# A change to a kernel

A Trainium2 kernel in raw Bass for eight cores. Each change is traced through the code before it is run; then its result is given, and at the end why.

## The inputs

From the reference program:

~~~python
kernel_name = 'mk_dlrm_tower_d1_rec_r8_51d1a9'
~~~

The reference program's inputs, by name, type and shape, before any split over the cores:

~~~text
dense_ctx: float32 [512, 16]
ids: int32 [512, 8]
tbl_0: float32 [1250, 1024]
tbl_1: float32 [1250, 1024]
tbl_2: float32 [1250, 1024]
tbl_3: float32 [1250, 1024]
tbl_4: float32 [12500, 1024]
tbl_5: float32 [1250, 1024]
tbl_6: float32 [1250, 1024]
tbl_7: float32 [1250, 1024]
W_top1: float32 [1040, 512]
b_top1: float32 [512]
W_top2: float32 [512, 256]
b_top2: float32 [256]
W_top3: float32 [256, 1]
L0_rec_Wn1: float32 [1024, 1024]
L0_rec_bn1: float32 [1024]
L0_rec_Wn2: float32 [1024, 1024]
L0_rec_bn2: float32 [1024]
L0_rec_Wa1: float32 [2048, 1024]
L0_rec_ba1: float32 [1024]
L0_rec_Wa2: float32 [1024, 1024]
L0_rec_ba2: float32 [1024]
L0_rec_Wo1: float32 [2048, 1024]
L0_rec_bo1: float32 [1024]
L0_rec_Wo2: float32 [1024, 1024]
L0_rec_bo2: float32 [1024]
L0_rec_not_idx: int32 [2]
L0_rec_and_pairs: int32 [2, 2]
L0_rec_or_pairs: int32 [1, 2]
~~~

## The kernel

This version passes the check below.

~~~python
from contextlib import ExitStack
import concourse.bass as bass
from concourse import mybir
ALU = mybir.AluOpType
ACT = mybir.ActivationFunctionType
AX = mybir.AxisListType
F32 = mybir.dt.float32
F32R = mybir.dt.float32r
I32 = mybir.dt.int32
CORES = 8
P = 128
R = 512 // CORES
H = 1024
KT = H // P
KH = KT // 2
NF = 8
NPAIR = 6
NG = NF // 2
NE = NF + 2
D1, D2, DC = 512, 256, 16
BANK = 512
SQ = 32
HALVES = ((0, KH), (KH, KH))
QUARTERS = ((0, KH), (KT, KH), (KH, KH), (KT + KH, KH))
def by_rows(layer, parts):
    return [(layer, k, n, c, BANK) for k, n in parts for c in (0, BANK)]
UNITS = (by_rows("n1", HALVES) + by_rows("n2", HALVES) + by_rows("a1", QUARTERS) + by_rows("o1", QUARTERS[:3])
         + [("o1", 12, 2, 0, BANK), ("o1", 12, 2, BANK, BANK), ("o1", 14, 2, 0, BANK), ("o1", 14, 2, BANK, BANK),
            ("a2", 0, 2, 0, BANK), ("a2", 2, 2, 0, BANK), ("a2", 4, 2, 0, BANK), ("a2", 6, 2, 0, BANK),
            ("o2", 0, 2, 0, BANK), ("o2", 2, 2, 0, BANK), ("o2", 4, 2, 0, BANK), ("o2", 6, 2, 0, BANK),
            ("a2", 0, 2, BANK, BANK), ("t1", 0, 2, 0, D1), ("a2", 2, 2, BANK, BANK), ("t1", 2, 2, 0, D1),
            ("a2", 4, 2, BANK, BANK), ("a2", 6, 2, BANK, BANK), ("o2", 0, 4, BANK, BANK // 2), ("o2", 4, 4, BANK, BANK // 2),
            ("o2", 0, 4, BANK + BANK // 2, BANK // 2), ("o2", 4, 2, BANK + BANK // 2, BANK // 2), ("o2", 6, 2, BANK + BANK // 2, BANK // 2), ("t1", 4, 2, 0, D1),
            ("t1", 6, 1, 0, D1), ("t1", 7, 1, 0, D1), ("t2", 0, 2, 0, D2), ("t2", 2, 2, 0, D2)])
N_UNIT = len(UNITS)
FIRST = {name: [v[0] for v in UNITS].index(name) for name in ("n1", "n2", "a1", "o1", "a2", "o2", "t1", "t2")}
U_N1, U_N2, U_A1, U_O1, U_A2, U_O2, U_T1, U_T2 = FIRST.values()
SPLIT = [u for u in range(N_UNIT) if UNITS[u][0] not in ("t1", "t2")]
Z_PARTS = ((0, 4), (4, 2), (6, 2))
UNIT = KHUNIT = KH * BANK
RAW_COLUMNS = 9 * UNIT
HI_COLUMNS = 4 * UNIT
IN_FLIGHT = 16
TOP_AT = 20
def unit(layer, row, column):
    return [v[0:2] + v[3:4] for v in UNITS].index((layer, row, column))
U_Z = (unit("o2", 6, 0), unit("o2", 4, BANK), unit("o2", 6, BANK + BANK // 2))
def split_no(u):
    return SPLIT.index(u)
def unit_columns(u):
    return UNITS[u][2] * UNITS[u][4]
def ring_places(units, columns):
    at, after, head = {}, {}, 0
    for u in units:
        n = unit_columns(u)
        if head + n > columns:
            head = 0
        at[u] = head
        after[u] = max([v + 1 for v in at if v != u and at[v] < head + n and head < at[v] + unit_columns(v)], default=0)
        head += n
    return at, after
RAW_AT, RAW_AFTER = ring_places(range(N_UNIT), RAW_COLUMNS)
HI_AT, HI_AFTER = ring_places(SPLIT, HI_COLUMNS)
B_N1, B_N2, B_A1, B_O1, B_A2, B_O2 = range(6)
SEL_N1, SEL_N2, SEL_A1, SEL_O1, SEL_Z = range(5)
N_SEL = 5
N_BIAS = 6
EK = 2 * N_BIAS
X_W = H
X_TIMES = X_W
X_LESS = X_TIMES + 2 * N_SEL
X_COLS = X_LESS + 1
TOP_K = DC + 1
T_1, T_IN = 0, D1
T_COLS = T_IN + R
I_IDS = 0
I_OFFS = I_IDS + NG
I_FIELD = I_OFFS + NG
I_MINE = I_FIELD + NF
I_COLS = I_MINE + 1
C_IDENT, C_SUM = 0, P
C_FIELD_NO = C_SUM + R
C_SECOND = C_FIELD_NO + NF
C_W3 = C_SECOND + 1
C_B2 = C_W3 + D2 // P
C_COLS = C_B2 + D2 // P
WARM_UP = 36
def program(nc, table, ints, consts, extras, top, stream, out):
    V = table.shape[0]
    with ExitStack() as ctx:
        used = [(nc.sbuf_base + 63) // 64 * 64]
        def place(name, shape, dt, at=None):
            size = 4
            for n in shape[1:]:
                size *= n
            if at is None:
                at = used[0]
                used[0] += (size + 31) // 32 * 32
            return nc.alloc_sbuf_tensor_at(name, shape, dt, offset=at)
        def area(size):
            at = used[0]
            used[0] += size
            return at
        at_ring = area(RAW_COLUMNS * 4)
        w_raw = place("w_raw", [P, RAW_COLUMNS], F32, at_ring)
        w_lo = place("w_lo", [P, RAW_COLUMNS], F32R, at_ring)
        w_hi = place("w_hi", [P, HI_COLUMNS], F32R)
        at_x, at_hid = area(2 * H * 4), area(2 * H * 4)
        x = place("x", [P, 2, KT, P], F32R, at_x)
        hid = place("hid", [P, 2, KT, P], F32R, at_hid)
        and1 = [place("and_first", [P, 2, KT, P], F32R, at_x), place("and_second", [P, 2, KT, P], F32R, at_hid)]
        at_rows = [area(H * 4) for _ in range(NG)]
        e_rows = [place(f"e_rows{g}", [P, H], F32, at_rows[g]) for g in range(NG)]
        rest = e_rows[0]
        or1 = place("or1", [P, 2, KT, 2, R], F32R)
        entries = place("entries", [P, KT, NE, R], F32)
        rows_a = place("rows_a", [P, H], F32)
        rows_b = place("rows_b", [P, H], F32, at_rows[2])
        t_rows = place("t_rows", [P, H], F32)
        at_st = area(3 * KT * 2 * R * 4)
        and2 = place("and2", [P, KT, 2, R], F32R, at_st)
        or2 = place("or2", [P, KT, 2, R], F32R, at_st + KT * 2 * R * 4)
        z = place("z", [P, KT, R], F32, at_st + 2 * KT * 2 * R * 4)
        extras_raw = place("extras_raw", [EK, X_COLS], F32, at_st)
        top_sb = place("top_sb", [TOP_K, T_COLS], F32)
        h1 = place("h1", [P, D1 // P, R], F32)
        h2 = place("h2", [P, D2 // P, R], F32)
        ex_hi = place("ex_hi", [EK, X_W], F32R)
        ex = place("ex", [EK, X_W], F32R)
        sel = place("sel", [EK, N_SEL, P], F32R)
        con = place("con", [P, C_COLS], F32)
        y_row = place("y_row", [1, R], F32)
        ints_i = place("ints_i", [P, I_COLS], I32)
        ints_f = place("ints_f", [P, I_COLS], F32)
        e_idx = place("e_idx", [P, NG], I32)
        slot_n0 = place("slot_n0", [P, NPAIR], F32)
        slot_n1 = place("slot_n1", [P, NPAIR], F32)
        slot_in = place("slot_in", [P, NPAIR], F32)
        slot_up = place("slot_up", [P, NPAIR], F32)
        slot_add = place("slot_add", [P, NPAIR], F32)
        slot_no = place("slot_no", [P, NPAIR], F32)
        slot_entry = place("slot_entry", [P, NPAIR], I32)
        slot_is = place("slot_is", [P, NPAIR, NF], F32)
        is_n0 = place("is_n0", [P, NF], F32)
        is_n1 = place("is_n1", [P, NF], F32)
        in_not = place("in_not", [P, NF], F32)
        paired = place("paired", [P, NF], F32)
        unpaired = place("unpaired", [P, NF], F32)
        n_paired = place("n_paired", [P, 1], F32)
        count = place("count", [P, 1], F32)
        inv_count = place("inv_count", [P, 1], F32)
        used_up = place("used_up", [P, NF], F32)
        alone = place("alone", [P, NF], F32)
        w_rest = place("w_rest", [P, NG], F32)
        is_mine = place("is_mine", [P, NF], F32)
        t_pick = place("t_pick", [P, NF], F32)
        t_sum = place("t_sum", [P, 1], F32)
        same = place("same", [P, 1], F32)
        again = place("again", [P, 1], F32)
        t_once = place("t_once", [P, 1], F32)
        w_t = place("w_t", [P, 1], F32)
        nc.sbuf_tensor("fence", [P, used[0] - nc.sbuf_base], mybir.dt.uint8).__enter__()
        acc = [ctx.enter_context(nc.psum_tensor(f"acc{i}", [P, H], F32)) for i in range(2)]
        tps = [ctx.enter_context(nc.psum_tensor(f"tps{i}", [P, KT, P], F32)) for i in range(2)]
        def halved(h):
            return slice(h * KH, (h + 1) * KH)
        sums = [[t[:, h * KH:h * KH + KH // 2, :].rearrange("p k (j b) -> p (k j) b", j=2) for h in range(2)] for t in tps]
        h1_ps = [tps[1][:, f // 2 * KH, f % 2 * R:f % 2 * R + R] for f in range(D1 // P)]
        z_ps = [acc[0][:, 0:BANK], acc[0][:, BANK:BANK + BANK // 2], acc[1][:, 0:BANK // 2]]
        z_tps = [tps[0][:, 0:2, :].rearrange("p k (j b) -> p (k j) b", j=2), tps[0][:, KH, :].rearrange("p (k b) -> p k b", k=2),
                 tps[0][:, 2, :].rearrange("p (k b) -> p k b", k=2)]
        h2_ps = [acc[1 - f][:, BANK:BANK + R] for f in range(D2 // P)]
        y_ps = acc[1][0:1, BANK // 2:BANK // 2 + R]
        ident = con[:, C_IDENT:C_IDENT + P]
        half_sum = con[:, C_SUM:C_SUM + R]
        field_no = con[:, C_FIELD_NO:C_FIELD_NO + NF]
        pair_fields = ints_f[:, I_FIELD + 2:I_FIELD + NF]
        n0, n1 = ints_f[:, I_FIELD:I_FIELD + 1], ints_f[:, I_FIELD + 1:I_FIELD + 2]
        def sem(name):
            return ctx.enter_context(nc.semaphore(name))
        ints_in, consts_in, top_in = sem("ints_in"), sem("consts_in"), sem("top_in")
        extras_in = sem("extras_in")
        raw_in = [sem(f"raw_in{i}") for i in range(IN_FLIGHT)]
        hi_set, lo_set, unit_used = sem("hi_set"), sem("lo_set"), sem("unit_used")
        extras_hi, extras_lo = sem("extras_hi"), sem("extras_lo")
        prep, idx_set, entry_set = sem("prep"), sem("idx_set"), sem("entry_set")
        rows_in = [sem(f"rows_in{g}") for g in range(NG)]
        rest_weights, rest_added = sem("rest_weights"), sem("rest_added")
        emb_tp, emb_set, emb_late = sem("emb_tp"), [sem("emb_set0"), sem("emb_set1")], sem("emb_late")
        x_hi, x_lo = sem("x_hi"), sem("x_lo")
        n1_rows, hid_tp, hid_hi, hid_lo = sem("n1_rows"), sem("hid_tp"), sem("hid_hi"), sem("hid_lo")
        n2_rows, t_tp, t_set = sem("n2_rows"), sem("t_tp"), [sem("t_set0"), sem("t_set1")]
        slot_hi, slot_lo = sem("slot_hi"), sem("slot_lo")
        a1_rows, and_tp, and_hi, and_lo = sem("a1_rows"), sem("and_tp"), sem("and_hi"), sem("and_lo")
        o1_rows, or_tp, or_hi, or_lo = sem("o1_rows"), sem("or_tp"), sem("or_hi"), sem("or_lo")
        z_rows, z_tp, z_set = sem("z_rows"), sem("z_tp"), sem("z_set")
        h1_done, h1_set, h2_done, h2_set = sem("h1_done"), sem("h1_set"), sem("h2_done"), sem("h2_set")
        y_done, y_set, stored = sem("y_done"), sem("y_set"), sem("stored")
        HI, LO = 0, 1
        block = ctx.enter_context(nc.Block())
        @block.sync
        def _(sp):
            sp.dma_start(ints_i[:], ints).then_inc(ints_in, 16)
            at = 0
            for u in range(N_UNIT):
                n = unit_columns(u)
                if u in (1, 2):
                    sp.wait_ge(rows_in[u - 1], 16)
                after = max(RAW_AFTER[u], u - IN_FLIGHT + 1)
                if after > 0:
                    sp.wait_ge(unit_used, after)
                sp.dma_start(w_raw[:, RAW_AT[u]:RAW_AT[u] + n],
                             stream[at:at + P * n].rearrange("(p c) -> p c", p=P)).then_inc(raw_in[u % IN_FLIGHT], 16)
                at += P * n
                if u == TOP_AT:
                    sp.dma_start(top_sb[:], top).then_inc(top_in, 16)
            sp.wait_ge(stored, 16)
        @block.gpsimd
        def _(pool):
            pool.wait_ge(idx_set, 1)
            for g in range(NG):
                pool.indirect_dma_start(e_rows[g][:], None, table, bass.IndirectOffsetOnAxis(ap=e_idx[:, g:g + 1], axis=0),
                                        bounds_check=V - 1, oob_is_err=False).then_inc(rows_in[g], 16)
        @block.tensor
        def _(pe):
            def bank(a, b):
                return acc[a][:, b * BANK:(b + 1) * BANK]
            def part_of(x, part, k0):
                return lambda i: x[:, part, k0 + i, :]
            def both_of(x, k0):
                return lambda i: x[:, k0 + i].rearrange("p j b -> p (j b)")
            def hi_pass(u, dst, x_of, stop=False):
                pe.wait_ge(hi_set, split_no(u) + 1)
                _, _, tiles, _, n = UNITS[u]
                for i in range(tiles):
                    ins = pe.matmul(dst, x_of(i), w_hi[:, HI_AT[u] + i * n:HI_AT[u] + (i + 1) * n], start=False, stop=stop and i == tiles - 1)
                return ins
            def lo_pass(u, dst, x_of, stop=False):
                pe.wait_ge(lo_set, split_no(u) + 1)
                _, _, tiles, _, n = UNITS[u]
                for i in range(tiles):
                    ins = pe.matmul(dst, x_of(i), w_lo[:, RAW_AT[u] + i * n:RAW_AT[u] + (i + 1) * n], start=False, stop=stop and i == tiles - 1)
                return ins
            def bias(dst, n, b, kind, start=True):
                pe.matmul(dst, sel[:, kind, :], ex[:, b * BANK:b * BANK + n], start=start, stop=False)
            def transposes(tp, rows, h, done):
                for k in range(h * KH, (h + 1) * KH):
                    ins = pe.transpose(tp[:, k, :], rows[:, k * P:(k + 1) * P], ident)
                ins.then_inc(done, 1)
            def summed_transposes(dst, rows, done):
                for k in range(KH):
                    ins = pe.matmul(dst[:, k, :], rows[:, k * P:(k + 1) * P], half_sum, start=True, stop=True)
                ins.then_inc(done, 1)
            def busy(n):
                for _ in range(n):
                    pe.transpose(tps[1][:, KT - 1, :], ident, ident)
            pe.wait_ge(consts_in, 16)
            busy(WARM_UP)
            for g in range(NG):
                pe.wait_ge(rows_in[g], 16)
                for h in range(2):
                    if g >= 2:
                        pe.wait_ge(emb_set[h], g - 1)
                    transposes(tps[g % 2], e_rows[g], h, emb_tp)
            pe.wait_ge(extras_lo, 1)
            for b in range(2):
                bias(bank(0, b), BANK, b, SEL_N1)
                bias(bank(1, b), BANK, b, SEL_N2)
            for i in range(4):
                u, h, b = U_N1 + i, i // 2, i % 2
                pe.wait_ge(x_hi, 2 * h + 2)
                hi_pass(u, bank(0, b), part_of(x, HI, h * KH))
                lo_pass(u, bank(0, b), part_of(x, HI, h * KH))
                if i == 3:
                    pe.wait_ge(n1_rows, 1)
                    transposes(tps[0], rows_a, 0, hid_tp)
                pe.wait_ge(x_lo, 2 * h + 2)
                hi_pass(u, bank(0, b), part_of(x, LO, h * KH), h == 1).then_inc(unit_used, 1)
            for i in range(4):
                u, h, b = U_N2 + i, i // 2, i % 2
                pe.wait_ge(hid_hi, h + 1)
                hi_pass(u, bank(1, b), part_of(hid, HI, h * KH))
                lo_pass(u, bank(1, b), part_of(hid, HI, h * KH))
                if i == 0:
                    pe.wait_ge(n1_rows, 2)
                    transposes(tps[0], rows_a, 1, hid_tp)
                    for c in range(2):
                        bias(bank(0, c), BANK, c, SEL_A1)
                if i == 3:
                    pe.wait_ge(n2_rows, 1)
                    transposes(tps[1], t_rows, 0, t_tp)
                pe.wait_ge(hid_lo, h + 1)
                hi_pass(u, bank(1, b), part_of(hid, LO, h * KH), h == 1).then_inc(unit_used, 1)
            for i in range(8):
                u, q, b = U_A1 + i, i // 2, i % 2
                xs, k0 = and1[q % 2], q // 2 * KH
                pe.wait_ge(slot_hi, 2 * q + 2)
                hi_pass(u, bank(0, b), part_of(xs, HI, k0))
                lo_pass(u, bank(0, b), part_of(xs, HI, k0))
                if i == 0:
                    pe.wait_ge(n2_rows, 2)
                    transposes(tps[1], t_rows, 1, t_tp)
                pe.wait_ge(slot_lo, 2 * q + 2)
                hi_pass(u, bank(0, b), part_of(xs, LO, k0), q == 3).then_inc(unit_used, 1)
            for b in range(2):
                bias(bank(1, b), BANK, b, SEL_O1)
            for u in range(U_O1, U_A2):
                _, row, tiles, c0, _ = UNITS[u]
                i, j, b = u - U_O1, row // KT, c0 // BANK
                pe.wait_ge(slot_hi, 9 + j)
                pe.wait_ge(slot_lo, 9 + j)
                xs = both_of(or1[:, j], row % KT)
                hi_pass(u, bank(1, b), xs)
                lo_pass(u, bank(1, b), xs, row + tiles == 2 * KT).then_inc(unit_used, 1)
                if i in (1, 2):
                    pe.wait_ge(a1_rows, i)
                    summed_transposes(sums[0][i - 1], rows_a[:, (i - 1) * BANK:i * BANK], and_tp)
                if i == 3:
                    for c in range(2):
                        pe.matmul(z_ps[c], sel[:, SEL_Z, :], ex[:, c * BANK:c * BANK + (BANK, BANK // 2)[c]], start=True, stop=False)
                if i == 5:
                    pe.wait_ge(top_in, 16)
                    for h in range(2):
                        pe.wait_ge(t_set[h], 1)
                    for f in range(D1 // P):
                        pe.matmul(h1_ps[f], top_sb[:, T_1 + f * P:T_1 + (f + 1) * P], top_sb[:, T_IN:T_IN + R], start=f % 2 == 0, stop=False)
            def a2_unit(u):
                _, k0, tiles, c0, _ = UNITS[u]
                pe.wait_ge(and_hi, k0 // KH + 1)
                pe.wait_ge(and_lo, k0 // KH + 1)
                xs = both_of(and2, k0)
                if c0 == 0:
                    hi_pass(u, z_ps[0], xs)
                    lo_pass(u, z_ps[0], xs).then_inc(unit_used, 1)
                    return
                if k0 == 0:
                    pe.wait_ge(o1_rows, 1)
                    pe.matmul(z_ps[2], sel[:, SEL_Z, :], ex[:, BANK + BANK // 2:H], start=True, stop=False)
                pe.wait_ge(hi_set, split_no(u) + 1)
                for i in range(2 * tiles):
                    at = HI_AT[u] + i * BANK // 2
                    pe.matmul(z_ps[1 + i % 2], xs(i // 2), w_hi[:, at:at + BANK // 2], start=False, stop=False)
                pe.wait_ge(lo_set, split_no(u) + 1)
                for i in range(2 * tiles):
                    at = RAW_AT[u] + i * BANK // 2
                    ins = pe.matmul(z_ps[1 + i % 2], xs(i // 2), w_lo[:, at:at + BANK // 2], start=False, stop=False)
                ins.then_inc(unit_used, 1)
            def or_transposes(h):
                pe.wait_ge(and_lo, 2)
                pe.wait_ge(o1_rows, h + 1)
                summed_transposes(sums[0][h], rows_b[:, h * BANK:(h + 1) * BANK], or_tp)
            def o2_unit(u):
                _, k0, tiles, c0, n = UNITS[u]
                pe.wait_ge(or_hi, k0 // KH + 1)
                pe.wait_ge(or_lo, k0 // KH + 1)
                part = 0 if c0 < BANK else 1 if c0 == BANK else 2
                hi_pass(u, z_ps[part], both_of(or2, k0))
                lo_pass(u, z_ps[part], both_of(or2, k0), u in U_Z).then_inc(unit_used, 1)
            def t1_tile(u, k):
                pe.wait_ge(raw_in[u % IN_FLIGHT], 16 * (u // IN_FLIGHT + 1))
                for f in range(D1 // P):
                    at = RAW_AT[u] + (k - UNITS[u][1]) * D1 + f * P
                    ins = pe.matmul(h1_ps[f], w_raw[:, at:at + P], z[:, k, :], start=False, stop=k == KT - 1 and f % 2 == 1)
                    if k == KT - 1 and f == 1:
                        ins.then_inc(h1_done, 1)
                return ins
            def z_transposes(part):
                k0, tiles = Z_PARTS[part]
                pe.wait_ge(z_rows, part + 1)
                for k in range(tiles):
                    ins = pe.matmul(z_tps[part][:, k, :], rows_a[:, (k0 + k) * P:(k0 + k + 1) * P], half_sum, start=True, stop=True)
                ins.then_inc(z_tp, 1)
            a2_unit(unit("a2", 0, 0))
            or_transposes(0)
            a2_unit(unit("a2", 2, 0))
            or_transposes(1)
            a2_unit(unit("a2", 4, 0))
            a2_unit(unit("a2", 6, 0))
            o2_unit(unit("o2", 0, 0))
            o2_unit(unit("o2", 2, 0))
            o2_unit(unit("o2", 4, 0))
            o2_unit(unit("o2", 6, 0))
            a2_unit(unit("a2", 0, BANK))
            z_transposes(0)
            a2_unit(unit("a2", 2, BANK))
            pe.wait_ge(z_set, 1)
            t1_tile(unit("t1", 0, 0), 0)
            t1_tile(unit("t1", 0, 0), 1).then_inc(unit_used, 1)
            a2_unit(unit("a2", 4, BANK))
            t1_tile(unit("t1", 2, 0), 2)
            t1_tile(unit("t1", 2, 0), 3).then_inc(unit_used, 1)
            a2_unit(unit("a2", 6, BANK))
            o2_unit(unit("o2", 0, BANK))
            o2_unit(unit("o2", 4, BANK))
            o2_unit(unit("o2", 0, BANK + BANK // 2))
            z_transposes(1)
            o2_unit(unit("o2", 4, BANK + BANK // 2))
            o2_unit(unit("o2", 6, BANK + BANK // 2))
            pe.wait_ge(z_set, 2)
            t1_tile(unit("t1", 4, 0), 4)
            z_transposes(2)
            t1_tile(unit("t1", 4, 0), 5)
            pe.wait_ge(z_set, 3)
            t1_tile(unit("t1", 6, 0), 6)
            t1_tile(unit("t1", 7, 0), 7).then_inc(h1_done, 1)
            def t2_product(k, f):
                u = U_T2 + k // 2
                at = RAW_AT[u] + k % 2 * D2 + f * P
                return pe.matmul(h2_ps[f], w_raw[:, at:at + P], h1[:, k, :], start=k == 0, stop=k == D1 // P - 1)
            pe.wait_ge(raw_in[U_T2 % IN_FLIGHT], 16 * (U_T2 // IN_FLIGHT + 1))
            pe.wait_ge(h1_set, 1)
            t2_product(0, 0)
            t2_product(1, 0)
            t2_product(0, 1)
            pe.wait_ge(raw_in[(U_T2 + 1) % IN_FLIGHT], 16 * ((U_T2 + 1) // IN_FLIGHT + 1))
            pe.wait_ge(h1_set, 2)
            t2_product(2, 0)
            t2_product(3, 0).then_inc(h2_done, 1)
            t2_product(1, 1)
            t2_product(2, 1)
            t2_product(3, 1).then_inc(h2_done, 1)
            for f in range(D2 // P):
                pe.wait_ge(h2_set, f + 1)
                ins = pe.matmul(y_ps, con[:, C_W3 + f:C_W3 + f + 1], h2[:, f, :], start=f == 0, stop=f == D2 // P - 1)
            ins.then_inc(y_done, 1)
        @block.scalar
        def _(act):
            act.dma_start(con[:], consts).then_inc(consts_in, 16)
            act.dma_start(extras_raw[:], extras).then_inc(extras_in, 16)
            def weights_hi(u):
                act.wait_ge(raw_in[u % IN_FLIGHT], 16 * (u // IN_FLIGHT + 1))
                if HI_AFTER[u] > 0:
                    act.wait_ge(unit_used, HI_AFTER[u])
                n = unit_columns(u)
                act.copy(w_hi[:, HI_AT[u]:HI_AT[u] + n], w_raw[:, RAW_AT[u]:RAW_AT[u] + n]).then_inc(hi_set, 1)
            def read_out(rows, a, b, func, after, ready):
                cols = slice(b * BANK, (b + 1) * BANK)
                act.wait_ge(unit_used, after)
                act.activation(rows[:, cols], acc[a][:, cols], func).then_inc(ready, 1)
            def entry_hi(dst, entry, tiles, ready):
                act.copy(dst, entries[:, tiles, bass.ds(entry, 1), :]).then_inc(ready, 1)
            def halves_of(x):
                return x[:, HI].rearrange("p k (j b) -> p k j b", j=2)
            act.wait_ge(extras_in, 16)
            act.copy(ex_hi[:], extras_raw[:, 0:X_W])
            act.copy(sel[:].rearrange("p s (j b) -> p (s j) b", j=2),
                     extras_raw[:, X_TIMES:X_LESS].unsqueeze(2).broadcast_to([EK, 2 * N_SEL, R])).then_inc(extras_hi, 1)
            weights_hi(0)
            act.wait_ge(ints_in, 16)
            field = [act.value_load(ints_i[0:1, I_FIELD + j:I_FIELD + j + 1], min_val=0, max_val=NF - 1) for j in range(2)]
            act.wait_ge(entry_set, 1)
            slot = [act.value_load(slot_entry[0:1, s:s + 1], min_val=0, max_val=NE - 1) for s in range(NPAIR)]
            for g in range(NG):
                for h in range(2 if g < 2 else 1):
                    act.wait_ge(emb_tp, 2 * g + h + 1)
                    act.copy(entries[:, halved(h), 2 * g:2 * g + 2, :].rearrange("p k j b -> p k (j b)"),
                             tps[g % 2][:, halved(h), :]).then_inc(emb_set[h], 1)
                if g == 0:
                    act.wait_ge(rest_weights, 1)
                    act.activation(rest[:], rest[:], ACT.Copy, scale=w_rest[:, 0:1]).then_inc(rest_added, 1)
            for h in range(2):
                act.wait_ge(emb_set[h], (NG, 2)[h])
                if h == 1:
                    act.wait_ge(emb_late, 2)
                for j in range(2):
                    entry_hi(halves_of(x)[:, halved(h), j:j + 1, :], field[j], halved(h), x_hi)
                weights_hi(1 + h)
            weights_hi(3)
            weights_hi(4)
            read_out(rows_a, 0, 0, ACT.Relu, U_N1 + 3, n1_rows)
            weights_hi(5)
            act.wait_ge(hid_tp, 1)
            act.copy(hid[:, HI, halved(0), :], tps[0][:, halved(0), :]).then_inc(hid_hi, 1)
            read_out(rows_a, 0, 1, ACT.Relu, U_N1 + 4, n1_rows)
            weights_hi(6)
            weights_hi(7)
            act.wait_ge(hid_tp, 2)
            act.copy(hid[:, HI, halved(1), :], tps[0][:, halved(1), :]).then_inc(hid_hi, 1)
            weights_hi(8)
            weights_hi(9)
            read_out(t_rows, 1, 0, ACT.Tanh, U_N2 + 3, n2_rows)
            weights_hi(10)
            act.wait_ge(t_tp, 1)
            act.copy(entries[:, halved(0), NF:NE, :].rearrange("p k j b -> p k (j b)"), tps[1][:, halved(0), :]).then_inc(t_set[0], 1)
            act.wait_ge(t_set[0], 1)
            for j in range(2):
                entry_hi(halves_of(and1[0])[:, halved(0), j:j + 1, :], slot[2 * j], halved(0), slot_hi)
            read_out(t_rows, 1, 1, ACT.Tanh, U_N2 + 4, n2_rows)
            for j in range(2):
                entry_hi(halves_of(and1[1])[:, halved(0), j:j + 1, :], slot[2 * j + 1], halved(0), slot_hi)
            weights_hi(11)
            act.wait_ge(t_set[1], 1)
            for g in range(2):
                for j in range(2):
                    entry_hi(halves_of(and1[g])[:, halved(1), j:j + 1, :], slot[2 * j + g], halved(1), slot_hi)
                weights_hi(12 + g)
            for j in range(2):
                entry_hi(or1[:, j, :, HI:HI + 1, :], slot[4 + j], slice(0, KT), slot_hi)
                weights_hi(14 + j)
            weights_hi(16)
            weights_hi(17)
            for b in range(2):
                read_out(rows_a, 0, b, ACT.Relu, U_A1 + 7 + b, a1_rows)
                weights_hi(18 + b)
            weights_hi(20)
            for h in range(2):
                act.wait_ge(and_tp, h + 1)
                act.copy(and2[:, halved(h), HI, :], sums[0][h]).then_inc(and_hi, 1)
                weights_hi(21 + h)
            def or_copy(h):
                act.wait_ge(or_tp, h + 1)
                act.activation(or2[:, halved(h), HI, :], sums[0][h], ACT.Relu).then_inc(or_hi, 1)
            def z_copy(part):
                k0, tiles = Z_PARTS[part]
                act.wait_ge(z_tp, part + 1)
                act.copy(z[:, k0:k0 + tiles, :], z_tps[part]).then_inc(z_set, 1)
            for u in range(23, U_A2):
                weights_hi(u)
            weights_hi(unit("a2", 0, 0))
            act.wait_ge(rest_added, NG)
            read_out(rows_b, 1, 0, ACT.Copy, U_A2 - 1 + 0, o1_rows)
            weights_hi(unit("a2", 2, 0))
            read_out(rows_b, 1, 1, ACT.Copy, U_A2 - 1 + 1, o1_rows)
            weights_hi(unit("a2", 4, 0))
            or_copy(0)
            weights_hi(unit("a2", 6, 0))
            or_copy(1)
            weights_hi(unit("o2", 0, 0))
            weights_hi(unit("o2", 2, 0))
            weights_hi(unit("o2", 4, 0))
            weights_hi(unit("o2", 6, 0))
            weights_hi(unit("a2", 0, BANK))
            weights_hi(unit("a2", 2, BANK))
            z_copy(0)
            weights_hi(unit("a2", 4, BANK))
            weights_hi(unit("a2", 6, BANK))
            weights_hi(unit("o2", 0, BANK))
            weights_hi(unit("o2", 4, BANK))
            weights_hi(unit("o2", 0, BANK + BANK // 2))
            weights_hi(unit("o2", 4, BANK + BANK // 2))
            weights_hi(unit("o2", 6, BANK + BANK // 2))
            z_copy(1)
            z_copy(2)
            for h in range(2):
                act.wait_ge(h1_done, h + 1)
                act.activation(h1[:, 2 * h:2 * h + 2, :], tps[1][:, h * KH, :].rearrange("p (f b) -> p f b", f=2),
                               ACT.Relu).then_inc(h1_set, 1)
            for f in range(D2 // P):
                act.wait_ge(h2_done, f + 1)
                act.activation(h2[:, f, :], h2_ps[f], ACT.Relu, bias=con[:, C_B2 + f:C_B2 + f + 1]).then_inc(h2_set, 1)
            act.wait_ge(y_done, 1)
            act.copy(y_row[:], y_ps).then_inc(y_set, 1)
            act.wait_ge(y_set, 1)
            act.dma_start(out.rearrange("b o -> o b"), y_row[:]).then_inc(stored, 16)
        @block.vector
        def _(dve):
            links = [0]
            def link(ins):
                links[0] += 1
                ins.then_inc(prep, 1)
                dve.wait_ge(prep, links[0])
            def weights_lo(u):
                dve.wait_ge(hi_set, split_no(u) + 1)
                n = unit_columns(u)
                dve.tensor_tensor(w_lo[:, RAW_AT[u]:RAW_AT[u] + n], w_raw[:, RAW_AT[u]:RAW_AT[u] + n], w_hi[:, HI_AT[u]:HI_AT[u] + n].bitcast(F32),
                                  ALU.subtract).then_inc(lo_set, 1)
            def entry_lo(dst, hi, entry, tiles, ready):
                dve.tensor_tensor(dst, entries[:, tiles, bass.ds(entry, 1), :], hi.bitcast(F32), ALU.subtract).then_inc(ready, 1)
            def halves_of(x, part):
                return x[:, part].rearrange("p k (j b) -> p k j b", j=2)
            def add_rest(n):
                dve.wait_ge(rest_added, n)
                if n < NG:
                    dve.wait_ge(rows_in[n], 16)
                else:
                    dve.wait_ge(n2_rows, 2)
                rows, w = (e_rows[n], w_rest[:, n:n + 1]) if n < NG else (t_rows, w_t)
                dve.scalar_tensor_tensor(out=rest[:], in0=rows[:], scalar=w[:, 0:1], in1=rest[:],
                                         op0=ALU.mult, op1=ALU.add).then_inc(rest_added, 1)
            dve.wait_ge(ints_in, 16)
            dve.tensor_tensor(e_idx[:], ints_i[:, I_IDS:I_IDS + NG], ints_i[:, I_OFFS:I_OFFS + NG], ALU.add).then_inc(idx_set, 1)
            link(dve.tensor_copy(ints_f[:], ints_i[:]))
            dve.tensor_scalar(slot_n0[:], pair_fields, n0, None, ALU.is_equal)
            dve.tensor_scalar(slot_up[:], pair_fields, -1.0, float(NE - 1), ALU.mult, ALU.add)
            link(dve.tensor_scalar(slot_n1[:], pair_fields, n1, None, ALU.is_equal))
            link(dve.tensor_tensor(slot_in[:], slot_n0[:], slot_n1[:], ALU.max))
            link(dve.tensor_tensor(slot_add[:], slot_in[:], slot_up[:], ALU.mult))
            link(dve.tensor_tensor(slot_add[:], slot_add[:], slot_n0[:], ALU.subtract))
            link(dve.tensor_tensor(slot_no[:], slot_add[:], pair_fields, ALU.add))
            dve.tensor_copy(slot_entry[:], slot_no[:]).then_inc(entry_set, 1)
            dve.wait_ge(consts_in, 16)
            dve.tensor_scalar(is_n0[:], field_no, n0, None, ALU.is_equal)
            dve.tensor_scalar(is_n1[:], field_no, n1, None, ALU.is_equal)
            dve.tensor_tensor(same[:], n0, n1, ALU.is_equal)
            dve.tensor_scalar(is_mine[:], field_no, ints_f[:, I_MINE:I_MINE + 1], None, ALU.is_equal)
            link(dve.tensor_tensor(slot_is[:], pair_fields.unsqueeze(2).broadcast_to([P, NPAIR, NF]),
                                   field_no.unsqueeze(1).broadcast_to([P, NPAIR, NF]), ALU.is_equal))
            dve.tensor_tensor(in_not[:], is_n0[:], is_n1[:], ALU.max)
            dve.scalar_tensor_tensor(out=again[:], in0=same[:], scalar=-1.0, in1=con[:, C_SECOND:C_SECOND + 1], op0=ALU.mult, op1=ALU.mult)
            link(dve.tensor_reduce(paired[:], slot_is[:].rearrange("p s f -> p f s"), AX.X, ALU.max))
            dve.tensor_scalar(unpaired[:], paired[:], -1.0, 1.0, ALU.mult, ALU.add)
            dve.tensor_tensor(used_up[:], paired[:], in_not[:], ALU.max)
            link(dve.tensor_reduce(n_paired[:], paired[:], AX.X, ALU.add))
            dve.tensor_tensor(t_pick[:], is_mine[:], unpaired[:], ALU.mult)
            link(dve.tensor_scalar(count[:], n_paired[:], -1.0, float(NF + NPAIR // 2), ALU.mult, ALU.add))
            dve.tensor_reduce(t_sum[:], t_pick[:], AX.X, ALU.add)
            link(dve.reciprocal(inv_count[:], count[:]))
            dve.scalar_tensor_tensor(out=t_once[:], in0=again[:], scalar=1.0, in1=inv_count[:], op0=ALU.add, op1=ALU.mult)
            link(dve.tensor_scalar(alone[:], used_up[:], 0.0, inv_count[:, 0:1], ALU.is_equal, ALU.mult))
            by_pair = alone[:].rearrange("p (g j) -> p g j", j=2)
            dve.tensor_tensor(w_t[:], t_sum[:], t_once[:], ALU.mult)
            dve.tensor_copy(w_rest[0:R, :], by_pair[0:R, :, 0])
            dve.tensor_copy(w_rest[R:P, :], by_pair[R:P, :, 1]).then_inc(rest_weights, 1)
            dve.wait_ge(rest_weights, 1)
            dve.wait_ge(extras_hi, 1)
            dve.scalar_tensor_tensor(out=ex[:], in0=ex_hi[:].bitcast(F32), scalar=extras_raw[:, X_LESS:X_LESS + 1],
                                     in1=extras_raw[:, 0:X_W], op0=ALU.mult, op1=ALU.add).then_inc(extras_lo, 1)
            field = [dve.value_load(ints_i[0:1, I_FIELD + j:I_FIELD + j + 1], min_val=0, max_val=NF - 1) for j in range(2)]
            weights_lo(0)
            add_rest(1)
            dve.wait_ge(entry_set, 1)
            slot = [dve.value_load(slot_entry[0:1, s:s + 1], min_val=0, max_val=NE - 1) for s in range(2)]
            for g in range(2, NG):
                dve.wait_ge(emb_tp, 2 * g + 2)
                dve.tensor_copy(entries[:, halved(1), 2 * g:2 * g + 2, :].rearrange("p k j b -> p k (j b)"),
                                tps[g % 2][:, halved(1), :]).then_inc(emb_late, 1)
                if g == 2:
                    add_rest(2)
            for h in range(2):
                dve.wait_ge(emb_set[h], (NG, 2)[h])
                if h == 1:
                    dve.wait_ge(emb_late, 2)
                for j in range(2):
                    dve.wait_ge(x_hi, 2 * h + j + 1)
                    entry_lo(halves_of(x, LO)[:, halved(h), j:j + 1, :], halves_of(x, HI)[:, halved(h), j:j + 1, :],
                             field[j], halved(h), x_lo)
                weights_lo(1 + h)
            weights_lo(3)
            add_rest(3)
            slot += [dve.value_load(slot_entry[0:1, s:s + 1], min_val=0, max_val=NE - 1) for s in range(2, 3)]
            weights_lo(4)
            slot += [dve.value_load(slot_entry[0:1, s:s + 1], min_val=0, max_val=NE - 1) for s in range(3, 4)]
            weights_lo(5)
            slot += [dve.value_load(slot_entry[0:1, s:s + 1], min_val=0, max_val=NE - 1) for s in range(4, NPAIR)]
            dve.wait_ge(hid_hi, 1)
            dve.tensor_tensor(hid[:, LO, halved(0), :], tps[0][:, halved(0), :], hid[:, HI, halved(0), :].bitcast(F32),
                              ALU.subtract).then_inc(hid_lo, 1)
            weights_lo(6)
            weights_lo(7)
            dve.wait_ge(hid_hi, 2)
            dve.tensor_tensor(hid[:, LO, halved(1), :], tps[0][:, halved(1), :], hid[:, HI, halved(1), :].bitcast(F32),
                              ALU.subtract).then_inc(hid_lo, 1)
            weights_lo(8)
            weights_lo(9)
            weights_lo(10)
            def and_lo_part(g, h):
                for j in range(2):
                    dve.wait_ge(slot_hi, 4 * h + 2 * g + j + 1)
                    entry_lo(halves_of(and1[g], LO)[:, halved(h), j:j + 1, :], halves_of(and1[g], HI)[:, halved(h), j:j + 1, :],
                             slot[2 * j + g], halved(h), slot_lo)
            and_lo_part(0, 0)
            and_lo_part(1, 0)
            dve.wait_ge(t_tp, 2)
            dve.tensor_copy(entries[:, halved(1), NF:NE, :].rearrange("p k j b -> p k (j b)"), tps[1][:, halved(1), :]).then_inc(t_set[1], 1)
            dve.wait_ge(t_set[1], 1)
            weights_lo(11)
            for g in range(2):
                and_lo_part(g, 1)
                weights_lo(12 + g)
            for j in range(2):
                dve.wait_ge(slot_hi, 9 + j)
                entry_lo(or1[:, j, :, LO:LO + 1, :], or1[:, j, :, HI:HI + 1, :], slot[4 + j], slice(0, KT), slot_lo)
                weights_lo(14 + j)
            for u in range(16, 20):
                weights_lo(u)
                if u == 18:
                    add_rest(NG)
            weights_lo(20)
            for h in range(2):
                dve.wait_ge(and_hi, h + 1)
                dve.tensor_tensor(and2[:, halved(h), LO, :], sums[0][h], and2[:, halved(h), HI, :].bitcast(F32),
                                  ALU.subtract).then_inc(and_lo, 1)
                weights_lo(21 + h)
            def or_rest(h):
                dve.wait_ge(or_hi, h + 1)
                dve.scalar_tensor_tensor(out=or2[:, halved(h), LO, :], in0=sums[0][h], scalar=0.0,
                                         in1=or2[:, halved(h), HI, :].bitcast(F32), op0=ALU.max, op1=ALU.subtract).then_inc(or_lo, 1)
            def z_read_out(part):
                k0, tiles = Z_PARTS[part]
                cols = slice(k0 * P, (k0 + tiles) * P)
                dve.wait_ge(unit_used, U_Z[part] + 1)
                dve.scalar_tensor_tensor(out=rows_a[:, cols], in0=z_ps[part], scalar=inv_count[:, 0:1], in1=rest[:, cols],
                                         op0=ALU.mult, op1=ALU.add).then_inc(z_rows, 1)
            for u in range(23, U_A2):
                weights_lo(u)
            weights_lo(unit("a2", 0, 0))
            weights_lo(unit("a2", 2, 0))
            weights_lo(unit("a2", 4, 0))
            or_rest(0)
            weights_lo(unit("a2", 6, 0))
            or_rest(1)
            weights_lo(unit("o2", 0, 0))
            weights_lo(unit("o2", 2, 0))
            weights_lo(unit("o2", 4, 0))
            weights_lo(unit("o2", 6, 0))
            weights_lo(unit("a2", 0, BANK))
            dve.wait_ge(rest_added, NG + 1)
            z_read_out(0)
            weights_lo(unit("a2", 2, BANK))
            weights_lo(unit("a2", 4, BANK))
            weights_lo(unit("a2", 6, BANK))
            weights_lo(unit("o2", 0, BANK))
            weights_lo(unit("o2", 4, BANK))
            weights_lo(unit("o2", 0, BANK + BANK // 2))
            z_read_out(1)
            weights_lo(unit("o2", 4, BANK + BANK // 2))
            weights_lo(unit("o2", 6, BANK + BANK // 2))
            z_read_out(2)
def kernel(**inputs):
    import numpy as np
    import concourse.bacc as bacc
    from concourse.bass_utils import run_bass_kernel_spmd
    a = {n: np.asarray(v) for n, v in inputs.items()}
    tables = [a[f"tbl_{f}"] for f in range(NF)]
    offsets = np.cumsum([0] + [t.shape[0] for t in tables[:-1]])
    rec = {n: a["L0_rec_" + n] for n in ("Wn1", "bn1", "Wn2", "bn2", "Wa1", "ba1", "Wa2", "ba2", "Wo1", "bo1", "Wo2", "bo2")}
    fields = np.concatenate([a["L0_rec_not_idx"], a["L0_rec_and_pairs"].reshape(-1), a["L0_rec_or_pairs"].reshape(-1)])
    def by_place(v):
        return np.concatenate([v[:, 0::2], v[:, 1::2]], axis=0)
    second = np.repeat(np.arange(2), R)[:, None]
    consts = np.concatenate([np.eye(P), np.tile(np.eye(R), (2, 1)), np.tile(np.arange(NF), (P, 1)), second,
                             a["W_top3"].reshape(-1, P).T, a["b_top2"].reshape(-1, P).T], axis=1).astype(np.float32)
    times = np.zeros((N_BIAS, N_SEL, 2), np.float32)
    for kind, row in ((SEL_N1, B_N1), (SEL_N2, B_N2), (SEL_A1, B_A1)):
        times[row, kind, :] = 1
    for kind, row, n in ((SEL_O1, B_O1, 1), (SEL_Z, B_A2, 2), (SEL_Z, B_O2, 1)):
        times[row, kind, 0] = n
    biases = np.zeros((N_BIAS, H), np.float32)
    for row, b in ((B_N1, rec["bn1"]), (B_N2, rec["bn2"]), (B_A1, rec["ba1"]), (B_O1, rec["bo1"]), (B_A2, rec["ba2"]),
                   (B_O2, rec["bo2"])):
        biases[row] = b
    top = np.zeros((TOP_K, T_IN), np.float32)
    top[:DC, T_1:T_1 + D1], top[DC, T_1:T_1 + D1] = a["W_top1"][H:], a["b_top1"]
    weights = {"n1": rec["Wn1"], "n2": rec["Wn2"], "a1": rec["Wa1"], "o1": rec["Wo1"], "a2": rec["Wa2"], "o2": rec["Wo2"],
               "t1": a["W_top1"][:H], "t2": a["W_top2"]}
    parts = [weights[name][k * P:(k + n) * P, c:c + m].reshape(n, P, m).transpose(1, 0, 2).reshape(-1) for name, k, n, c, m in UNITS]
    shared = {
        "table": np.concatenate(tables), "consts": consts, "stream": np.concatenate(parts),
        "extras": np.concatenate([np.tile(np.concatenate([biases, times.reshape(N_BIAS, -1)], axis=1), (2, 1)),
                                  np.repeat([0, -1], N_BIAS)[:, None]], axis=1).astype(np.float32),
    }
    in_maps = []
    for c in range(CORES):
        rows = slice(c * R, (c + 1) * R)
        ids = a["ids"][rows]
        in_maps.append({
            **shared,
            "ints": np.concatenate([by_place(ids), by_place(np.tile(offsets, (R, 1))), np.tile(fields, (P, 1)),
                                    np.repeat(fields[:2], R)[:, None]], axis=1).astype(ids.dtype),
            "top": np.concatenate([top, np.concatenate([a["dense_ctx"][rows].T, np.ones((1, R), np.float32)])], axis=1),
        })
    nc = bacc.Bacc("TRN2", target_bir_lowering=False, num_devices=1)
    order = ("table", "ints", "consts", "extras", "top", "stream")
    args = [nc.dram_tensor(n, in_maps[0][n].shape, mybir.dt.from_np(in_maps[0][n].dtype), kind="ExternalInput").ap() for n in order]
    out = nc.dram_tensor("out", (R, 1), F32, kind="ExternalOutput").ap()
    program(nc, *args, out)
    results = run_bass_kernel_spmd(nc, in_maps, core_ids=list(range(CORES))).results
    return np.concatenate([r["out"] for r in results], axis=0)
~~~

## The check

Each version is built for the chip and then run in the instruction-level simulator with its race detector on. The run must end, and the outputs must be finite and agree with the reference within bounds. A version can fail by a data race, a semaphore race, a deadlock, NaN or inf, wrong values, a read of memory that it has not written, or a refusal by the build. The simulator fills memory that was never written with NaN and refuses most reads of bytes that still belong to an earlier tile.

## Change 1, to the kernel above

~~~diff
--- before.py
+++ after.py
@@ -35,7 +35,7 @@
 N_UNIT = len(UNITS)
 FIRST = {name: [v[0] for v in UNITS].index(name) for name in ("n1", "n2", "a1", "o1", "a2", "o2", "t1", "t2")}
 U_N1, U_N2, U_A1, U_O1, U_A2, U_O2, U_T1, U_T2 = FIRST.values()
-SPLIT = [u for u in range(N_UNIT) if UNITS[u][0] not in ("t1", "t2")]
+SPLIT = [u for u in range(N_UNIT) if UNITS[u][0] != "t2" and (UNITS[u][0] != "t1" or UNITS[u][1] < KH)]
 Z_PARTS = ((0, 4), (4, 2), (6, 2))
 UNIT = KHUNIT = KH * BANK
 RAW_COLUMNS = 9 * UNIT
@@ -116,6 +116,8 @@
         entries = place("entries", [P, KT, NE, R], F32)
         rows_a = place("rows_a", [P, H], F32)
         rows_b = place("rows_b", [P, H], F32, at_rows[2])
+        rows_h1 = place("rows_h1", [P, D1], F32, at_rows[1])
+        z_split = place("z_split", [P, KH, 2, R], F32R, at_rows[3])
         t_rows = place("t_rows", [P, H], F32)
         at_st = area(3 * KT * 2 * R * 4)
         and2 = place("and2", [P, KT, 2, R], F32R, at_st)
@@ -170,6 +172,7 @@
         z_tps = [tps[0][:, 0:2, :].rearrange("p k (j b) -> p (k j) b", j=2), tps[0][:, KH, :].rearrange("p (k b) -> p k b", k=2),
                  tps[0][:, 2, :].rearrange("p (k b) -> p k b", k=2)]
         h2_ps = [acc[1 - f][:, BANK:BANK + R] for f in range(D2 // P)]
+        h1_rows_ps = acc[0][:, 0:D1]
         y_ps = acc[1][0:1, BANK // 2:BANK // 2 + R]
         ident = con[:, C_IDENT:C_IDENT + P]
         half_sum = con[:, C_SUM:C_SUM + R]
@@ -194,6 +197,7 @@
         a1_rows, and_tp, and_hi, and_lo = sem("a1_rows"), sem("and_tp"), sem("and_hi"), sem("and_lo")
         o1_rows, or_tp, or_hi, or_lo = sem("o1_rows"), sem("or_tp"), sem("or_hi"), sem("or_lo")
         z_rows, z_tp, z_set = sem("z_rows"), sem("z_tp"), sem("z_set")
+        z_hi, z_lo, h1_part, h1_rows = sem("z_hi"), sem("z_lo"), sem("h1_part"), sem("h1_rows")
         h1_done, h1_set, h2_done, h2_set = sem("h1_done"), sem("h1_set"), sem("h2_done"), sem("h2_set")
         y_done, y_set, stored = sem("y_done"), sem("y_set"), sem("stored")
         HI, LO = 0, 1
@@ -356,6 +360,24 @@
                 part = 0 if c0 < BANK else 1 if c0 == BANK else 2
                 hi_pass(u, z_ps[part], both_of(or2, k0))
                 lo_pass(u, z_ps[part], both_of(or2, k0), u in U_Z).then_inc(unit_used, 1)
+            def t1_rows(u):
+                _, k0, tiles, _, _ = UNITS[u]
+                if k0 == 0:
+                    pe.wait_ge(z_hi, 1)
+                    pe.wait_ge(z_lo, 1)
+                pe.wait_ge(hi_set, split_no(u) + 1)
+                for i in range(tiles):
+                    at = HI_AT[u] + i * D1
+                    pe.matmul(h1_rows_ps, z_split[:, k0 + i].rearrange("p j b -> p (j b)"), w_hi[:, at:at + D1], start=k0 + i == 0, stop=False)
+                pe.wait_ge(lo_set, split_no(u) + 1)
+                for i in range(tiles):
+                    at = RAW_AT[u] + i * D1
+                    ins = pe.matmul(h1_rows_ps, z_split[:, k0 + i].rearrange("p j b -> p (j b)"), w_lo[:, at:at + D1], start=False, stop=k0 + i == KH - 1)
+                return ins
+            def h1_transposes():
+                pe.wait_ge(h1_rows, 1)
+                for f in range(D1 // P):
+                    pe.matmul(h1_ps[f], rows_h1[:, f * P:(f + 1) * P], half_sum, start=False, stop=False)
             def t1_tile(u, k):
                 pe.wait_ge(raw_in[u % IN_FLIGHT], 16 * (u // IN_FLIGHT + 1))
                 for f in range(D1 // P):
@@ -383,24 +405,22 @@
             a2_unit(unit("a2", 0, BANK))
             z_transposes(0)
             a2_unit(unit("a2", 2, BANK))
-            pe.wait_ge(z_set, 1)
-            t1_tile(unit("t1", 0, 0), 0)
-            t1_tile(unit("t1", 0, 0), 1).then_inc(unit_used, 1)
+            t1_rows(unit("t1", 0, 0)).then_inc(unit_used, 1)
             a2_unit(unit("a2", 4, BANK))
-            t1_tile(unit("t1", 2, 0), 2)
-            t1_tile(unit("t1", 2, 0), 3).then_inc(unit_used, 1)
+            t1_rows(unit("t1", 2, 0)).then_inc(h1_part, 1)
             a2_unit(unit("a2", 6, BANK))
             o2_unit(unit("o2", 0, BANK))
+            h1_transposes()
             o2_unit(unit("o2", 4, BANK))
             o2_unit(unit("o2", 0, BANK + BANK // 2))
             z_transposes(1)
             o2_unit(unit("o2", 4, BANK + BANK // 2))
             o2_unit(unit("o2", 6, BANK + BANK // 2))
-            pe.wait_ge(z_set, 2)
+            pe.wait_ge(z_set, 1)
             t1_tile(unit("t1", 4, 0), 4)
             z_transposes(2)
             t1_tile(unit("t1", 4, 0), 5)
-            pe.wait_ge(z_set, 3)
+            pe.wait_ge(z_set, 2)
             t1_tile(unit("t1", 6, 0), 6)
             t1_tile(unit("t1", 7, 0), 7).then_inc(h1_done, 1)
             def t2_product(k, f):
@@ -530,11 +550,16 @@
             weights_hi(unit("o2", 4, 0))
             weights_hi(unit("o2", 6, 0))
             weights_hi(unit("a2", 0, BANK))
+            weights_hi(unit("t1", 0, 0))
             weights_hi(unit("a2", 2, BANK))
-            z_copy(0)
+            act.wait_ge(z_tp, 1)
+            act.copy(z_split[:, :, HI, :], z_tps[0]).then_inc(z_hi, 1)
+            weights_hi(unit("t1", 2, 0))
             weights_hi(unit("a2", 4, BANK))
             weights_hi(unit("a2", 6, BANK))
             weights_hi(unit("o2", 0, BANK))
+            act.wait_ge(h1_part, 1)
+            act.copy(rows_h1[:], h1_rows_ps).then_inc(h1_rows, 1)
             weights_hi(unit("o2", 4, BANK))
             weights_hi(unit("o2", 0, BANK + BANK // 2))
             weights_hi(unit("o2", 4, BANK + BANK // 2))
@@ -706,7 +731,11 @@
             weights_lo(unit("a2", 0, BANK))
             dve.wait_ge(rest_added, NG + 1)
             z_read_out(0)
+            weights_lo(unit("t1", 0, 0))
+            dve.wait_ge(z_hi, 1)
+            dve.tensor_tensor(z_split[:, :, LO, :], z_tps[0], z_split[:, :, HI, :].bitcast(F32), ALU.subtract).then_inc(z_lo, 1)
             weights_lo(unit("a2", 2, BANK))
+            weights_lo(unit("t1", 2, 0))
             weights_lo(unit("a2", 4, BANK))
             weights_lo(unit("a2", 6, BANK))
             weights_lo(unit("o2", 0, BANK))
~~~

### Trace

1. The diff, in order.
 - `SPLIT` now takes t1 rows 0 and 2, which changes `split_no`, `HI_AT` and `HI_AFTER`.
 - `rows_h1` is placed on `at_rows[1]` and `z_split` on `at_rows[3]`.
 - `h1_rows_ps` names acc[0] columns 0..511.
 - New semaphores are `z_hi`, `z_lo`, `h1_part` and `h1_rows`.
 - PE gets `t1_rows` and `h1_transposes`. The four early `t1_tile` calls go, and the `z_set` waits become 1 and 2.
 - ACT gets `weights_hi` for both t1 units, a `z_split` HI copy in place of `z_copy(0)`, and a `rows_h1` copy.
 - DVE gets two `weights_lo` calls and the `z_split` LO subtract.

2. Unit numbers. n1 is 0-3, n2 4-7, a1 8-15, o1 16-25, a2 left half 26-29, o2 left half 30-33. Then a2(0,512)=34, t1(0)=35, a2(2,512)=36, t1(2)=37, a2(4,512)=38, a2(6,512)=39, o2(0,512)=40, o2(4,512)=41, o2(0,768)=42, o2(4,768)=43, o2(6,768)=44. t1(4), t1(6), t1(7) are 45-47 and t2 is 48-49. SPLIT is now 0..44, so `split_no(u)` equals u. ACT issues `weights_hi` as 34, 35, 36, 37, 38 and on to 44, and DVE issues `weights_lo` in the same order, so the counted `hi_set` and `lo_set` match.

3. The w_hi ring has 8192 columns. Units 0-21 take 2048 each, with 20 at 0 and 21 at 2048. 22-25 take 4096..8191, 26-33 one full turn of 1024 each, then 34 at 0, 35 at 1024, 36 at 2048, 37 at 3072, 38 at 4096, 39 at 5120, 40 at 6144, 41 at 7168, 42 at 0, 43 at 1024 and 44 at 1536 (512 columns each). `HI_AFTER[35]`=28 and `HI_AFTER[42]`=35; for 43 and 44 it is 36.

4. Does 36 really mean that unit 35 was read? PE uses 34, then 36, then 35, so the count 36 comes from unit 36. ACT could thus overwrite unit 35's columns with unit 43. However, ACT passes `act.wait_ge(h1_part, 1)` before `weights_hi(43)`, and `h1_part` comes from unit 37's last matmul, behind unit 35 on PE. The Trainium skill's TensorE page says matmuls start and complete in program order. The overwrite is ordered.

5. Raw ring, 18432 columns. Units 45-49 sit at 12288 to 15359 and replace 26-28, so `RAW_AFTER` stays at 29 or below, and `u - IN_FLIGHT + 1` is at most 34. The sync queue never waits for more than 34.

6. SBUF aliases. `z_split` is 4*2*64=512 words inside e_rows3's 1024. That buffer's last readers are PE's early transposes and `add_rest(3)`. ACT has passed `act.wait_ge(rest_added, NG)`: increments are 1 from ACT and three from `add_rest(1..3)`, making 4. PE's transposes lie before its later `z_tp`, which ACT also awaits. `rows_h1` is 512 words over e_rows1, whose readers finished by the same chain. Both use explicit addresses, so no space is added.

7. Who writes `z_split` before its first read? ACT writes HI after `z_tp`≥1. DVE waits `z_hi` and writes LO. PE waits both at k0 == 0. All 512 words are covered. DVE takes one PSUM operand and one SBUF operand, both starting at partition 0, which is legal.

8. PSUM. `h1_rows_ps` is acc[0] bank 0, the place of z_ps[0]. DVE's read of z_ps[0] precedes `z_rows` 1, which PE awaited. The start=True at k 0 clears only that bank, while z_ps[1] accumulates in bank 1 and z_ps[2] in acc[1]. ACT reads bank 0 after `h1_part`, and PE does not write it again. `z_transposes(2)` writes tps[0] bank 0, whose readers ended before `z_hi` and `z_lo`. The `h1_transposes` matmuls use start=False onto groups opened at i == 5 and before row 4's products, so addition holds.

9. Order among engines around the new work: PE unit 36 needs DVE's LO subtract first, which needs `z_hi`, which ACT gives after `weights_hi(36)` (HI_AFTER 29) and `z_tp` 1. PE issued `z_transposes(0)` before unit 36. No cycle there. `h1_rows` needs `h1_part`, which needs hi and lo of 37; both precede on their queues. No cycle either.

10. Removed lines. `t1_tile(unit("t1", 2, 0), 3).then_inc(unit_used, 1)` became `t1_rows(unit("t1", 2, 0)).then_inc(h1_part, 1)`. Does anything still count unit 37 in `unit_used`? Units 0-25 give 26, units 26-33 bring 34, unit 34 gives 35, unit 36 gives 36, unit 35 gives 37. Unit 37 adds nothing. Unit 38 gives 38, 39 gives 39, 40 gives 40, 41 gives 41, 42 gives 42, 43 gives 43, 44 gives 44. t1 units 45-47 and t2 do not increment it.

11. Among the readers of that count: `dve.wait_ge(unit_used, U_Z[part] + 1)` with U_Z = (33, 41, 44). Part 0 wants 34, which is met. Part 1 wants 42, now met one unit late, after unit 42; PE issues 42 before `z_transposes(1)`, and its weights are made before `z_read_out(1)`, so it passes. Part 2 wants 45. The greatest value ever reached is 44.

12. Consequence: DVE stays at `z_read_out(2)`, `z_rows` stays at 2, PE stops in `z_transposes(2)` at `pe.wait_ge(z_rows, 3)`, ACT stops in `z_copy(2)` at `z_tp` 3, and sync waits on `stored`. No queue has another increment of `unit_used`.

13. The aliases, banks and ring reuse close on explicit waits. The missing increment is independent of schedule and leaves a wait of 45 against a maximum of 44. The forecast is a hang near the end, before any output is stored.

Verdict before the run: it deadlocks (chance of passing: 2 in 100).

### Result

The version deadlocked.

~~~text
DeadlockException: Deadlock detected!
simulate(): machine quiescent with 36 timeline(s) still parked — deadlock:
  core 0 I-1338: parked on SemWait { wait: SyncWait { sync_type: semaphore, id: 159, ant_name: Some("z_tp"), wait_mode: sem_ge_imm, wait_value: Some(3), wait_reg: None }, receive_overhead_ns: 8 }
  core 0 I-1717: parked on SemWait { wait: SyncWait { sync_type: semaphore, id: 122, ant_name: Some("unit_used"), wait_mode: sem_ge_imm, wait_value: Some(45), wait_reg: None }, receive_overhead_ns: 7 }
  core 0 I-1718: parked on SemWait { wait: SyncWait { sync_type: semaphore, id: 171, ant_name: Some("stored"), wait_mode: sem_ge_imm, wait_value: Some(16), wait_reg: None }, receive_overhead_ns: 0 }
  core 0 I-1732: parked on SemWait { wait: SyncWait { sync_type: semaphore, id: 96, ant_name: Some("barrier_Pool_Activation_PE_DVE_SP_gather"), wait_mode: sem_ge_imm, wait_value: Some(4), wait_reg: None }, receive_overhead_ns: 8 }
[cut]
~~~

## Trying a fix

Steps 10 to 12 found this: the parked `unit_used` wait for 45 is DVE's `z_read_out(2)`, one above the reachable 44, and `z_tp` 3 and `stored` 16 follow from it. Unit 37 must again increment `unit_used`; ACT can count that increment in place of `h1_part`.

~~~diff
--- before.py
+++ after.py
@@ -198,5 +198,5 @@
         o1_rows, or_tp, or_hi, or_lo = sem("o1_rows"), sem("or_tp"), sem("or_hi"), sem("or_lo")
         z_rows, z_tp, z_set = sem("z_rows"), sem("z_tp"), sem("z_set")
-        z_hi, z_lo, h1_part, h1_rows = sem("z_hi"), sem("z_lo"), sem("h1_part"), sem("h1_rows")
+        z_hi, z_lo, h1_rows = sem("z_hi"), sem("z_lo"), sem("h1_rows")
         h1_done, h1_set, h2_done, h2_set = sem("h1_done"), sem("h1_set"), sem("h2_done"), sem("h2_set")
         y_done, y_set, stored = sem("y_done"), sem("y_set"), sem("stored")
@@ -408,5 +408,5 @@
             t1_rows(unit("t1", 0, 0)).then_inc(unit_used, 1)
             a2_unit(unit("a2", 4, BANK))
-            t1_rows(unit("t1", 2, 0)).then_inc(h1_part, 1)
+            t1_rows(unit("t1", 2, 0)).then_inc(unit_used, 1)
             a2_unit(unit("a2", 6, BANK))
             o2_unit(unit("o2", 0, BANK))
@@ -559,5 +559,5 @@
             weights_hi(unit("a2", 6, BANK))
             weights_hi(unit("o2", 0, BANK))
-            act.wait_ge(h1_part, 1)
+            act.wait_ge(unit_used, unit("a2", 4, BANK) + 1)
             act.copy(rows_h1[:], h1_rows_ps).then_inc(h1_rows, 1)
             weights_hi(unit("o2", 4, BANK))
~~~

PE increments in the order 34, 36, 35, 38, 37, so unit 37 brings 39, exactly ACT's new wait, and unit 44 brings 45. Unit 41 brings 42 for `z_read_out(1)`. Unit 43's reuse of unit 35's `w_hi` columns stays behind the wait for 39. The risk is a second fault in the late z and h1 path that the deadlock hid; the recounted waits and bank uses there look closed. Chance of passing: 90 in 100.

The patched version passed the check.

The run confirms that the deadlock is gone and that no second fault shows in the simulator; the patched version was not run on a chip. The patch cures the fault and gives up nothing of the change, but ties ACT's wait for 39 to PE's issue order. Lowering part 2's threshold to 44 would also be reachable, though part 1 would still wait one unit longer than it needs. The three hunks ran together, so none is proven alone.

## Why change 1 failed

The deciding rule comes from the code: a threshold above the sum of all increments is never met. Before the change, every unit up to the last one that `z_read_out` waits for added one to `unit_used`, the t1 units among them, so `U_Z[part] + 1` was always reachable. A chip would hang too (not run), since the Trainium skill's "Debugging Trainium Hangs" lists unsatisfiable semaphore waits as a cause.

The trace in hindsight. The forecast was right, and by the real cause. Steps 10 and 11 decided it, and both hold: they ran the `unit_used` total through PE's issue order and set the maximum against the last wait. PE's stop at `z_rows` 3 in step 12 stays an inference from the code. The aliases and bank reuse of steps 6 to 8 stand in the patched version, whose pass supports them in the simulator. Step 4's ordering there, like ACT's read of bank 0 in step 8, rests on the wait for 39.

To carry over. When an increment of a shared running-count semaphore is dropped or moved to another semaphore, recount the total in the producer's issue order and compare it with every remaining threshold, above all the last one.
